# A change to a kernel

A Trainium2 kernel in raw Bass. Each change is traced through the code before it is run; then its result is given, and at the end why.

## The inputs

From the reference program:

~~~python
kernel_name = 'mk_cond_seq_d2_seqx_r8_2ebdb4'
~~~

The reference program's inputs, by name, type and shape:

~~~text
x: float32 [8, 128, 144]
cond_1152: float32 [8, 144]
L0_cond_W_qkv: float32 [144, 432]
L0_cond_b_qkv: float32 [432]
L0_cond_W_proj: float32 [144, 144]
L0_cond_b_proj: float32 [144]
L0_cond_W_fc1: float32 [144, 576]
L0_cond_b_fc1: float32 [576]
L0_cond_W_fc2: float32 [576, 144]
L0_cond_b_fc2: float32 [144]
L0_cond_W_ada: float32 [144, 864]
L0_cond_b_ada: float32 [864]
L1_cond_qkv_w: float32 [144, 432]
L1_cond_qkv_b: float32 [432]
L1_cond_out_w: float32 [144, 144]
L1_cond_out_b: float32 [144]
L1_cond_w1: float32 [144, 576]
L1_cond_b1: float32 [576]
L1_cond_w2: float32 [576, 144]
L1_cond_b2: float32 [144]
L1_cond_ada_w: float32 [144, 864]
L1_cond_ada_b: float32 [864]
~~~

## The kernel

This version passes the check below. Parts that the changes do not touch are left out, as marked.

~~~python
import concourse.bass as bass
from concourse import mybir
from contextlib import ExitStack
def dit_two_blocks(nc, x, cond_t, w_ada, w_qkv, w_proj, w_fc1, w_fc2, marks, out):
    F32 = mybir.dt.float32
    F32R = mybir.dt.float32r
    ALU = mybir.AluOpType
    ACT = mybir.ActivationFunctionType
    AX = mybir.AxisListType
    B, T, C = x.shape
    L = w_qkv.shape[0]
    P = 128
    H = 16
    D = C // H
    R = C - P
    F = w_fc1.shape[2]
    MT = -(-F // P)
    FR = F - (MT - 1) * P
    HP = P // 4
    G = H // 4
    GB = 4
    NG = B // GB
    BANK = 512
    HALF = H * T // 2
    EPS = 1e-6
    SCALE = 1.0 / 3.0
    ADA = 6 * C
    LO_R, HI_R, ONES, LO_A = C, C + R, C + 2 * R, 2 * P
    MAX_HI, MAX_LO = 3 * D, 3 * D + 1
    ctx = ExitStack()
    with ctx:
        def sb(name, shape, dt=F32):
            return ctx.enter_context(nc.sbuf_tensor(name, shape, dt))
        def sem(name):
            return ctx.enter_context(nc.semaphore(name))
        X = sb("X", [P, B, C])
        MOD1 = sb("MOD1", [P, B, 3 * C])
        MOD2 = sb("MOD2", [P, B, 3 * C])
        consts = sb("consts", [P, P + 1])
        ident, low_row = consts[:, 0:P], consts[:, P:P + 1]
        ident_r = sb("ident_r", [P, P], F32R)
        cT = sb("cT", [P, 2, B])
        ce = sb("ce", [P, 2, B])
        cr = sb("cr", [P, 2, B])
        cs = sb("cs", [P, 2, B])
        wada = sb("wada", [P, L, 2, ADA])
        ada = sb("ada", [B, L, ADA])
        raw_q = sb("raw_q", [P, 2, 3 * C])
        wq = sb("wq", [P, 3, 3 * C], F32R)
        raw_1 = sb("raw_1", [P, 2, MT * P])
        w1 = sb("w1", [P, 3, MT * P], F32R)
        split_hi = sb("split_hi", [P, MT * P], F32R)
        split_lo = sb("split_lo", [P, MT * P])
# ... lines 54 to 66 left out
        HS = sb("HS", [P, 2, 3 * P], F32R)
        HT = sb("HT", [P, 3, T], F32R)
        HTM = sb("HTM", [P, NG, 3, GB * T], F32R)
        QK = sb("QK", [P, 3, 2, H * HP], F32R)
        V = sb("V", [P, 4, H * HP])
        KT = sb("KT", [P, 2, G * T], F32R)
        Q1T = sb("Q1T", [P, 2, G * T], F32R)
        Q2T = sb("Q2T", [P, G * T], F32R)
        KBD = sb("KBD", [P, 3, G, 4 * T], F32R)
        nm = sb("nm", [P, H])
        Pr = sb("Pr", [P, H * T])
        OT = sb("OT", [P, G * T])
# ... lines 79 to 82 left out
        tmp2 = sb("tmp2", [P, 2, C])
        GE = sb("GE", [P, NG, MT, GB * T])
        S1 = ctx.enter_context(nc.psum_tensor("S1", [P, 2 * BANK], F32))
        S2 = ctx.enter_context(nc.psum_tensor("S2", [P, 2 * BANK], F32))
        b4, b5, b6, b7 = (ctx.enter_context(nc.psum_tensor(f"bank{i}", [P, BANK], F32)) for i in (4, 5, 6, 7))
        fc1_bank = [S1[:, 0:BANK], S1[:, BANK:], S2[:, 0:BANK], S2[:, BANK:]]
        ada_bank = [fc1_bank[0], b4, b5, b5]
        ada_dram = nc.dram_tensor("ada_scratch", (L, B, ADA), F32, kind="Internal").ap()
        x_in = [sem("x_first_in"), sem("x_rest_in")]
        const_in = sem("const_in")
        cond_in = sem("cond_in")
        wada_in = [sem(f"wada{i}_in") for i in range(2 * L)]
        wada_rest_in = [sem(f"wada{i}_rest_in") for i in range(L)]
        raw_q_in = sem("raw_q_in")
# ... lines 97 to 99 left out
        mod1_first = sem("mod1_first")
        mod1_first_mm = sem("mod1_first_mm")
        mod1_in = [sem(f"mod1_{b}_in") for b in (0, 2, 4)]
        mod2_in = [sem(f"mod2_{i}_in") for i in range(B // 2)]
        kbd_in = [sem(f"kbd{i}_in") for i in range(3)]
        out_done = sem("out_done")
        ada_out = [sem(f"ada{i}_out") for i in range(2 * L)]
        dve_step = sem("dve_step")
        pool_step = sem("pool_step")
        cleared = sem("cleared")
        pool_cleared = sem("pool_cleared")
        dve_cleared = sem("dve_cleared")
        silu_e = sem("silu_e")
        silu_done = sem("silu_done")
        ident_ready = sem("ident_ready")
        ada_mm = sem("ada_mm")
        ada_ready = sem("ada_ready")
# ... lines 117 to 124 left out
        h_ready = sem("h_ready")
# ... lines 126 to 157 left out
        def fc2_bank(l, b):
            return b7 if l == L - 1 and b % 2 else b4
        def s1_bank(b, half):
            return S2 if b == 0 and half == 1 else S1
        def heads(ap):
            return ap.rearrange("p (h r) -> p h r", r=HP)
        FIRST, LAST = -3, B + 1
        def norms(i):
            if i < B - 4:
                return [i + 3]
            return {B - 4: [B - 1, B], B: [i + 4, i + 5], B + 1: [i + 5]}.get(i, [i + 4])
        def transposes(i):
            return norms(i - 1) if i > FIRST else []
        block = ctx.enter_context(nc.Block())
        @block.sync
        def _(sp):
            def load(to, frm, s):
                sp.dma_start(to, frm).then_inc(s, 16)
            def load_split(raw, w, l, n, s):
                load(raw[:, 0, 0:n], w[l, 0:P, :], s)
                load(raw[0:w.shape[1] - P, 1, 0:n], w[l, P:, :], s)
            def load_ada(l, half):
                cols = slice(half * 3 * C, (half + 1) * 3 * C)
                load(wada[:, l, 0, cols], w_ada[l, 0:P, cols], wada_in[2 * l + half])
            def store_ada(l, half):
                cols = slice(half * 3 * C, (half + 1) * 3 * C)
                sp.wait_ge(ada_ready, 2 * l + half + 1)
                load(ada_dram[l, :, cols], ada[:, l, cols], ada_out[2 * l + half])
            def mods(l, b0, b1, half):
                return ada_dram[l, b0:b1, half * 3 * C:(half + 1) * 3 * C].partition_broadcast(P)
            def load_qkv(l):
                if l > 0:
                    sp.wait_ge(wq_ready, l)
                load_split(raw_q, w_qkv, l, 3 * C, raw_q_in)
            def load_proj(l):
                if l > 0:
                    sp.wait_ge(proj_done, B * l)
                load(wp[:, 0, :], w_proj[l, 0:P, :], wp_in)
                load(wp[0:R + 1, 1, :], w_proj[l, P:C + 1, :], wp_in)
            def load_fc1(l):
                if l > 0:
                    sp.wait_ge(w1_ready, l)
                load_split(raw_1, w_fc1, l, F, raw_1_in)
            def load_fc2(l):
                if l > 0:
                    sp.wait_ge(fc2_done, B * l)
                load(w2[:, 0:MT - 1, :], w_fc2[l, 0:(MT - 1) * P, :].rearrange("(m p) c -> p m c", p=P), w2_in)
                load(w2[0:FR + 1, MT - 1, :], w_fc2[l, (MT - 1) * P:F + 1, :], w2_in)
            def load_mod1(l):
                sp.wait_ge(ada_out[2 * l], 16)
                if l > 0:
                    sp.wait_ge(mul_done, B * (l - 1) + GB)
                for k, (b0, b1) in enumerate(((0, 2), (2, 4), (4, B))):
                    if l == 0 and k == 0:
                        continue
                    if l > 0 and b1 == B:
                        sp.wait_ge(mul_done, B * l)
                    load(MOD1[:, b0:b1, :], mods(l, b0, b1, 0), mod1_in[k])
            def load_mod2(l, pair):
                if pair == 0:
                    sp.wait_ge(ada_out[2 * l + 1], 16)
                if l > 0 and pair == 0:
                    sp.wait_ge(mul2_done, B * l)
                load(MOD2[:, 2 * pair:2 * pair + 2, :], mods(l, 2 * pair, 2 * pair + 2, 1), mod2_in[pair])
            load_ada(0, 0)
            sp.wait_ge(cleared, 1)
            load(cT[:, 0, :], cond_t[0:P, :], cond_in)
            load(cT[0:R, 1, :], cond_t[P:C, :], cond_in)
            load(wada[0:R + 1, 0, 1, :], w_ada[0, P:C + 1, :], wada_rest_in[0])
            load_ada(0, 1)
            load(X[:, 0, :], x[0, :, :], x_in[0])
            sp.wait_ge(cleared, 2)
            load_qkv(0)
            load(consts[:], marks, const_in)
            load(wada[0:R + 1, 1, 1, :], w_ada[1, P:C + 1, :], wada_rest_in[1])
            for half in range(2):
                load_ada(1, half)
            load(X[:, 1:B, :], x[1:B, :, :].rearrange("b t c -> t b c"), x_in[1])
            store_ada(0, 0)
            load_mod1(0)
            sp.wait_ge(cleared, 3)
            load_fc1(0)
            load_proj(0)
            def move_k(n):
                if n < 3:
                    sp.wait_ge(pool_cleared, n + 2)
                sp.wait_ge(kt_evac, n + 1)
                if n >= 3:
                    sp.wait_ge(s2_done[1], n - 2)
                for j in range(4):
                    r = slice(HP * j, HP * (j + 1))
                    load(KBD[r, n % 3, :, j * T:(j + 1) * T].bitcast(F32),
                         KT[r, n % 2, :].rearrange("p (g t) -> p g t", g=G).bitcast(F32), kbd_in[n % 3])
            for l in range(L):
                for b in range(B):
                    move_k(B * l + b)
                    if l == 0 and b == 1:
                        store_ada(0, 1)
                    if b == 2:
                        load_fc2(l)
                    if b >= 3 and b - 3 < B // 2:
                        load_mod2(l, b - 3)
                    if b == 5 and l + 1 < L:
                        load_qkv(l + 1)
                if l + 1 < L:
                    store_ada(l + 1, 0)
                    load_mod1(l + 1)
                    store_ada(l + 1, 1)
                    load_fc1(l + 1)
                    load_proj(l + 1)
            for b in range(B):
                sp.wait_ge(x2_done, B * (L - 1) + b + 1)
                load(out[b, :, :], X[:, b, :], out_done)
            sp.wait_ge(out_done, 16 * B)
        @block.gpsimd
        def _(pool):
            steps, masks = [0], [0]
            def link(ins):
                steps[0] += 1
                ins.then_inc(pool_step, 1)
                pool.wait_ge(pool_step, steps[0])
            def low_weights(l, part, raw, w, n, hi, ready):
                if part == 0:
                    pool.wait_ge(hi, 2 * l + 1)
                    nc.gpsimd.tensor_scalar(split_lo[:, 0:n], split_hi[:, 0:n].bitcast(F32), low_row, 1.0,
                                            ALU.mult, ALU.mult).then_inc(masked, 1)
                elif part == 1:
                    masks[0] += 1
# ... lines 286 to 291 left out
            def inv_std(q):
                pool.wait_ge(stats_done, q + 1)
                link(nc.gpsimd.tensor_scalar(veps[:, q % 2:q % 2 + 1], mv[:, q % 2, 1:2], 1.0, EPS, ALU.mult, ALU.add))
                nc.gpsimd.tensor_tensor(rstd[:, q % 2:q % 2 + 1], veps[:, q % 2:q % 2 + 1], mhalf[:],
                                        ALU.pow).then_inc(rstd_done, 1)
            def modulate(q, l, b):
                k = slice(q % 2, q % 2 + 1)
                pool.wait_ge(rstd_done, q + 1)
                link(nc.gpsimd.tensor_scalar(shift0[:, k], mv[:, q % 2, 0:1], rstd[:, k], -1.0, ALU.mult, ALU.mult))
                link(nc.gpsimd.tensor_scalar(h1[:], X[:, b, :], rstd[:, k], shift0[:, k], ALU.mult, ALU.add))
                if l == 0 and b < 2:
                    pool.wait_ge(mod1_first, b + 1)
                else:
                    pool.wait_ge(mod1_in[min(b // 2, 2)], 16 * l if b < 2 else 16 * (l + 1))
                link(nc.gpsimd.tensor_tensor(h2[:], h1[:], MOD1[:, b, C:2 * C], ALU.mult))
                nc.gpsimd.tensor_tensor(hf[:, q % 2, :], h2[:], MOD1[:, b, 0:C], ALU.add).then_inc(h_ready, 1)
            def low_part(q):
                hs, h = HS[:, q % 2, :], hf[:, q % 2, :]
# ... lines 310 to 313 left out
            def add_residual(n, b):
                pool.wait_ge(mul_done, n + 1)
                nc.gpsimd.tensor_tensor(X[:, b, :], X[:, b, :], tmp[:, n % 2, :], ALU.add).then_inc(x1_done, 1)
            def slot(l, i):
                q0, n = 2 * B * l, B * l + i
                for q in norms(i):
                    inv_std(q0 + q)
                    if q < B:
                        modulate(q0 + q, l, q)
                if 2 <= i < 5:
                    low_weights(l, i - 2, raw_1, w1, MT * P, w1_hi, w1_ready)
                if 6 <= i < 9 and l + 1 < L:
                    low_weights(l + 1, i - 6, raw_q, wq, 3 * C, wq_hi, wq_ready)
                for q in norms(i):
                    low_part(q0 + q)
                if 0 <= i - 2 < B:
                    add_residual(n - 2, i - 2)
# ... lines 331 to 349 left out
        def _(act):
            def high_weights(part, l, raw, w, n, arrived, hi):
                if part == 0:
                    act.wait_ge(arrived, 32 * (l + 1))
                    nc.scalar.copy(split_hi[:, 0:n], raw[:, 1, 0:n]).then_inc(hi, 1)
                else:
                    nc.scalar.copy(w[:, 0, 0:n], raw[:, 0, 0:n]).then_inc(hi, 1)
            def high_part(q):
                act.wait_ge(h_ready, q + 1)
                if q >= 2:
                    act.wait_ge(t1_done, q - 1)
                nc.scalar.copy(HS[:, q % 2, 0:C], hf[:, q % 2, :]).then_inc(hs_hi, 1)
            def evac_ht(q, n):
                act.wait_ge(t1_done, q + 1)
                if n > 0:
                    act.wait_ge(qkv_done, n)
                nc.scalar.copy(HT[:].rearrange("p k t -> p (k t)"), b5[:, 0:3 * T]).then_inc(ht_evac, 1)
            def split_qkv(n):
                act.wait_ge(qkv_done, n + 1)
                if n >= 3:
                    act.wait_ge(t3_done, n - 2)
                if n >= 4:
                    act.wait_ge(pv_done[1], n - 3)
                for k, slot in ((0, 0), (1, D)):
                    src = b5[:, k * C:(k + 1) * C].rearrange("p (h d) -> p h d", d=D)
                    dst = heads(QK[:, n % 3, k, :])[:, :, slot:slot + 2 * D].rearrange("p h (s d) -> p h s d", d=D)
                    nc.scalar.copy(dst, src.unsqueeze(2).broadcast_to([P, H, 2, D]))
                nc.scalar.copy(heads(V[:, n % 4, :])[:, :, 0:D],
                               b5[:, 2 * C:3 * C].rearrange("p (h d) -> p h d", d=D)).then_inc(split_done, 1)
            def evac_q1(n):
                act.wait_ge(tq_done, n + 1)
                if n >= 2:
                    act.wait_ge(s1_done[1], n - 1)
                nc.scalar.copy(Q1T[:, n % 2, :], b7[:]).then_inc(q1_evac, 1)
            def evac_q2(n):
                act.wait_ge(t3_done, n + 1)
                if n > 0:
                    act.wait_ge(s2_done[1], n)
                nc.scalar.copy(Q2T[:], b6[:]).then_inc(q2_evac, 1)
            def exp_half(n, half):
                act.wait_ge(s2_done[half], n + 1)
                if n > 0:
                    act.wait_ge(pv_done[half], n)
                nc.scalar.activation(Pr[:, half * HALF:(half + 1) * HALF], S2[:], ACT.Exp,
                                     scale=SCALE).then_inc(exp_done[half], 1)
            def evac_ot(n):
                act.wait_ge(pv_done[1], n + 1)
                if n > 0:
                    act.wait_ge(t4_done, n)
                nc.scalar.copy(OT[:], b7[:]).then_inc(ot_evac, 1)
            def evac_o(n):
                act.wait_ge(t5_done, n + 1)
                if n > 0:
                    act.wait_ge(proj_done, n)
                nc.scalar.copy(oT[:].rearrange("p k t -> p (k t)"), b4[:, 0:2 * T]).then_inc(o_evac, 1)
            def evac_htm(q, n):
                act.wait_ge(t1_done, q + 1)
                gg, g, c = n // GB, n // GB % NG, n % GB * T
                if gg >= NG:
                    act.wait_ge(fc1_done, MT * (gg - 1))
                nc.scalar.copy(HTM[:, g, :, c:c + T],
                               b5[:, 0:3 * T].rearrange("p (k t) -> p k t", k=3)).then_inc(ht_evac, 1)
            def gelu(gg, g, m):
                act.wait_ge(fc1_done, MT * gg + m + 1)
                if gg >= NG:
                    act.wait_ge(fc2_done, GB * (gg - 1))
                rows = P if m < MT - 1 else FR
                nc.scalar.activation(GE[0:rows, g, m, :], fc1_bank[(MT * g + m) % 4][0:rows, :],
                                     ACT.Gelu_apprx_tanh).then_inc(gelu_done, 1)
            def finish_ada(l, half):
                act.wait_ge(ada_mm, 2 * l + half + 1)
                for k in range(3):
                    cols = slice((3 * half + k) * C, (3 * half + k + 1) * C)
                    last = nc.scalar.activation(ada[:, l, cols], ada_bank[2 * l + half][0:B, k * C:(k + 1) * C],
                                                ACT.Copy, bias=float(k == 1))
                last.then_inc(ada_ready, 1)
            def slot(l, i):
                q0, n0 = 2 * B * l, B * l
                for q in transposes(i)[0:1]:
                    if q < B:
                        evac_ht(q0 + q, n0 + q)
                    else:
                        evac_htm(q0 + q, n0 + q - B)
                if i == LAST:
                    nc.scalar.activation(table[:], mhalf[:], ACT.Gelu_apprx_tanh)
                if l == 0 and i == -2:
                    act.wait_ge(mod1_first_mm, 2)
                    nc.scalar.copy(MOD1[:, 1, :], b7[:, 0:3 * C]).then_inc(mod1_first, 1)
                if 0 <= i + 1 < B:
                    evac_q1(n0 + i + 1)
                if i in (1, 2):
                    high_weights(i - 1, l, raw_1, w1, MT * P, raw_1_in, w1_hi)
                if i in (6, 7) and l + 1 < L:
                    if i == 6:
                        act.wait_ge(qkv_done, n0 + B)
                    high_weights(i - 6, l + 1, raw_q, wq, 3 * C, raw_q_in, wq_hi)
                if 0 <= i - 1 < B:
                    exp_half(n0 + i - 1, 0)
                if 0 <= i + 2 < B:
                    split_qkv(n0 + i + 2)
                if l + 1 < L and B - 1 <= i <= B:
                    finish_ada(l + 1, i - B + 1)
                if 0 <= i - 2 < B:
                    evac_o(n0 + i - 2)
                for q in norms(i):
                    high_part(q0 + q)
                if i == 0:
                    nc.scalar.activation(table[:], mhalf[:], ACT.Exp)
                if 0 <= i - 1 < B:
                    exp_half(n0 + i - 1, 1)
                if 0 <= i < B:
                    evac_q2(n0 + i)
                if 0 <= i - 1 < B:
                    evac_ot(n0 + i - 1)
                for q in transposes(i)[1:]:
                    evac_htm(q0 + q, n0 + q - B)
                if i == LAST:
                    for m in range(3):
                        gelu(NG * l, 0, m)
            act.wait_ge(cond_in, 32)
            nc.scalar.activation(ce[:], cT[:], ACT.Exp, scale=-1.0).then_inc(silu_e, 1)
            for part in range(2):
                high_weights(part, 0, raw_q, wq, 3 * C, raw_q_in, wq_hi)
            act.wait_ge(mod1_first_mm, 1)
            for k in range(3):
                cols = slice(k * C, (k + 1) * C)
                last = nc.scalar.activation(MOD1[:, 0, cols], b6[:, cols], ACT.Copy, bias=float(k == 1))
            last.then_inc(mod1_first, 1)
            act.wait_ge(dve_cleared, 1)
            slot(0, FIRST)
            finish_ada(0, 0)
            act.wait_ge(dve_cleared, 2)
            act.wait_ge(pool_cleared, 1)
            for i in (-2, -1):
                slot(0, i)
            for l in range(L):
                for i in range(LAST + 1):
                    slot(l, i)
                    if l == 0 and i == 0:
                        finish_ada(0, 1)
                q0, n0 = 2 * B * l + B, B * l
                gelu(NG * l, 0, 3)
                high_part(q0 + B - 1)
                gelu(NG * l, 0, 4)
                evac_htm(q0 + B - 2, n0 + B - 2)
                evac_htm(q0 + B - 1, n0 + B - 1)
# ... lines 496 to 500 left out
        def _(dve):
            steps = [0]
            def link(ins):
                steps[0] += 1
                ins.then_inc(dve_step, 1)
                dve.wait_ge(dve_step, steps[0])
            def norm_stats(q, b):
                if q >= 2:
                    dve.wait_ge(h_ready, q - 1)
                link(nc.vector.bn_stats(bst[:, q % 2, :], X[:, b, :]))
                nc.vector.bn_aggr(mv[:, q % 2, :], bst[:, q % 2, :]).then_inc(stats_done, 1)
            def scale_mlp(q, l, b):
                dve.wait_ge(stats_done, q + 1)
                dve.wait_ge(mod2_in[b // 2], 16 * (l + 1))
                nc.vector.scalar_tensor_tensor(out=h1m[:, q % 2, :], in0=X[:, b, :], scalar=mv[:, q % 2, 0:1],
                                               in1=MOD2[:, b, C:2 * C],
                                               op0=ALU.subtract, op1=ALU.mult).then_inc(scaled, 1)
            def shift_mlp(q, l, b):
                dve.wait_ge(scaled, B * l + b + 1)
                dve.wait_ge(rstd_done, q + 1)
                dve.wait_ge(hs_lo, q - 1)
                nc.vector.scalar_tensor_tensor(out=hf[:, q % 2, :], in0=h1m[:, q % 2, :], scalar=rstd[:, q % 2:q % 2 + 1],
                                               in1=MOD2[:, b, 0:C],
                                               op0=ALU.mult, op1=ALU.add).then_inc(h_ready, 1)
            def modulate_first():
                dve.wait_ge(stats_done, 1)
                dve.wait_ge(mod1_first, 1)
                link(nc.vector.scalar_tensor_tensor(out=h1m[:, 0, :], in0=X[:, 0, :], scalar=mv[:, 0, 0:1],
                                                    in1=MOD1[:, 0, C:2 * C],
                                                    op0=ALU.subtract, op1=ALU.mult))
                dve.wait_ge(rstd_done, 1)
                nc.vector.scalar_tensor_tensor(out=hf[:, 0, :], in0=h1m[:, 0, :], scalar=rstd[:, 0:1],
                                               in1=MOD1[:, 0, 0:C],
                                               op0=ALU.mult, op1=ALU.add).then_inc(h_ready, 1)
            def low_part(q):
                hs, h = HS[:, q % 2, :], hf[:, q % 2, :]
# ... lines 537 to 558 left out
            def evac_kt(n):
                dve.wait_ge(tk_done, n + 1)
                if n >= 2:
                    dve.wait_ge(kbd_in[(n - 2) % 3], 64 * ((n - 2) // 3 + 1))
                nc.vector.tensor_copy(KT[:, n % 2, :], b6[:]).then_inc(kt_evac, 1)
            def neg_max(b, n, half):
                dve.wait_ge(s1_done[half], n + 1)
# ... lines 566 to 589 left out
            def residual2(l, b):
                n = B * l + b
                dve.wait_ge(fc2_done, n + 1)
                nc.vector.tensor_tensor(tmp2[:, n % 2, :], fc2_bank(l, b)[:, 0:C], MOD2[:, b, 2 * C:3 * C],
                                        ALU.mult).then_inc(mul2_done, 1)
                dve.wait_ge(mul2_done, n + 1)
                nc.vector.tensor_tensor(X[:, b, :], X[:, b, :], tmp2[:, n % 2, :], ALU.add).then_inc(x2_done, 1)
            def stats(l, q):
                n = B * l
                if q >= B:
                    dve.wait_ge(x1_done, n + q - B + 1)
                elif l == 0:
                    dve.wait_ge(x_in[min(q, 1)], 16)
                else:
                    dve.wait_ge(x2_done, n - B + q + 1)
                norm_stats(2 * B * l + q, q % B)
            def slot(l, i):
                q0, n = 2 * B * l, B * l + i
                if l > 0 and i < 0:
                    residual2(l - 1, i + 4)
                if 0 <= i + 1 < B:
                    evac_kt(n + 1)
                if 0 <= i < B:
                    neg_max(i, n, 0)
                if l > 0 and i == 1:
                    residual2(l - 1, GB + 2)
                if 0 <= i - 2 < B:
                    normalise(n - 2)
                for q in norms(i):
                    if q >= B:
                        scale_mlp(q0 + q, l, q - B)
                        shift_mlp(q0 + q, l, q - B)
                if 0 <= i < B:
                    neg_max(i, n, 1)
                    split_max(n)
                if l > 0 and i == 0:
                    residual2(l - 1, GB)
                if 0 <= i + 2 < B:
                    low_qk(n + 2)
                if l > 0 and i in (0, 1):
                    residual2(l - 1, GB + 2 * i + 1)
                if 0 <= i - 2 < B:
                    gate(n - 2, i - 2)
                for q in norms(i + 1) if i < LAST else [2 * B - 1]:
                    stats(l, q)
            nc.vector.memset(cT[:], 0.0).then_inc(cleared, 1)
            nc.vector.memset(raw_q[:, 1, :], 0.0).then_inc(cleared, 1)
            nc.vector.memset(cs[:, 1, :], 1.0)
            nc.vector.memset(raw_1[:], 0.0).then_inc(cleared, 1)
            link(nc.vector.memset(HS[:].bitcast(F32), 0.0))
            nc.vector.memset(HS[:, :, ONES:ONES + 2].bitcast(F32), 1.0).then_inc(dve_cleared, 1)
            dve.wait_ge(cond_in, 32)
            dve.wait_ge(silu_e, 1)
            link(nc.vector.tensor_scalar_add(ce[:], ce[:], 1.0))
            link(nc.vector.reciprocal(cr[:], ce[:]))
            for r, k in ((P, 0), (R, 1)):
                last = nc.vector.tensor_tensor(cs[0:r, k, :], cT[0:r, k, :], cr[0:r, k, :], ALU.mult)
            last.then_inc(silu_done, 1)
            nc.vector.memset(QK[:, :, 0, :].bitcast(F32), 0.0)
            stats(0, 0)
            link(nc.vector.memset(QK[:, :, 1, :].bitcast(F32), 0.0))
            for third in range(3):
                last = nc.vector.memset(heads(QK[:, third, 1, :])[:, :, MAX_HI:MAX_LO + 1].bitcast(F32), 1.0)
            last.then_inc(dve_cleared, 1)
            modulate_first()
            dve.wait_ge(const_in, 16)
            nc.vector.tensor_copy(ident_r[:], ident).then_inc(ident_ready, 1)
            low_weights_first()
            link(nc.vector.memset(o[:], 0.0))
# ... lines 659 to 674 left out
        def _(pe):
            def transpose_h(q):
                pe.wait_ge(hs_lo, q + 1)
                for k in range(3):
                    last = nc.tensor.transpose(b5[:, k * T:(k + 1) * T].bitcast(F32R),
                                               HS[:, q % 2, k * P:(k + 1) * P], ident_r[:])
                last.then_inc(t1_done, 1)
            def qkv(l, b, q, n):
                if b == 0:
                    pe.wait_ge(wq_ready, l + 1)
                pe.wait_ge(ht_evac, q + 1)
                pairs = ((0, 0), (0, 1), (1, 2), (2, 0))
                for k, (h, w) in enumerate(pairs):
                    last = nc.tensor.matmul(b5[:, 0:3 * C], HT[:, h, :], wq[:, w, :], start=(k == 0), stop=(k == 3))
                last.then_inc(qkv_done, 1)
# ... lines 690 to 710 left out
            def scores_for_max(b, n, half):
                if n == 0 and half == 0:
                    pe.wait_ge(ada_ready, 1)
                elif b == 0 and half == 0:
                    pe.wait_ge(gelu_done, MT * NG * (n // B))
                if half == 0:
                    pe.wait_ge(kbd_in[n % 3], 64 * (n // 3 + 1))
                    pe.wait_ge(q1_evac, n + 1)
                    if n > 0:
                        pe.wait_ge(max_done[1], n)
                elif b > 0:
                    pe.wait_ge(max_done[0], n + 1)
                for k in range(2):
                    g = 2 * half + k
                    last = nc.tensor.matmul(s1_bank(b, half)[:, k * BANK:(k + 1) * BANK], Q1T[:, n % 2, g * T:(g + 1) * T],
                                            KBD[:, n % 3, g, :], start=True, stop=True)
                last.then_inc(s1_done[half], 1)
            def transpose_q2(b, n):
                pe.wait_ge(nm_done, n + 1)
                pe.wait_ge(kt_evac, n + 2 if b + 1 < B else n + 1)
                for g in range(G):
                    last = nc.tensor.transpose(b6[:, g * T:(g + 1) * T].bitcast(F32R),
                                               QK[:, n % 3, 0, g * P:(g + 1) * P], ident_r[:])
                last.then_inc(t3_done, 1)
# ... lines 735 to 748 left out
            def values(b, n, half):
                pe.wait_ge(exp_done[half], n + 1)
                if half == 0:
                    if b + 2 < B:
                        pe.wait_ge(q1_evac, n + 3)
                    elif n > 0:
                        pe.wait_ge(ot_evac, n)
                for h in range(half * H // 2, (half + 1) * H // 2):
                    g, j = h // 4, h % 4
                    last = nc.tensor.matmul(b7[HP * j:HP * (j + 1), g * T:(g + 1) * T],
                                            V[:, n % 4, HP * h:HP * (h + 1)], Pr[:, h * T:(h + 1) * T],
                                            start=True, stop=True)
                last.then_inc(pv_done[half], 1)
            def transpose_ot(l, b, n):
                pe.wait_ge(ot_evac, n + 1)
                if b > 0:
                    pe.wait_ge(mul_done, n)
                elif l > 0:
                    pe.wait_ge(mul2_done, n)
                else:
                    pe.wait_ge(ada_ready, 2)
                for g in range(G):
                    last = nc.tensor.transpose(b4[:, g * T:(g + 1) * T], OT[:, g * T:(g + 1) * T], ident)
                last.then_inc(t4_done, 1)
            def transpose_o(n):
                pe.wait_ge(norm_done, n + 1)
                for k in range(2):
                    last = nc.tensor.transpose(b4[:, k * T:(k + 1) * T], o[:, k * P:(k + 1) * P], ident)
                last.then_inc(t5_done, 1)
# ... lines 778 to 785 left out
            def fc1(l, g, m):
                k = MT * g + m
                if m == 0:
                    pe.wait_ge(ht_evac, 2 * B * l + B + GB * (g + 1))
                    pe.wait_ge(w1_ready, l + 1)
                if k >= 4:
                    pe.wait_ge(gelu_done, MT * NG * l + k - 3)
                elif k == 0:
                    pe.wait_ge(max_done[1], B * (l + 1))
                elif k == 2:
                    pe.wait_ge(exp_done[1], B * (l + 1))
                pairs = ((0, 0), (0, 2), (1, 0), (2, 1))
                for s, (w, h) in enumerate(pairs):
                    last = nc.tensor.matmul(fc1_bank[k % 4], w1[:, w, m * P:(m + 1) * P], HTM[:, g, h, :],
                                            start=(s == 0), stop=(s == 3))
                last.then_inc(fc1_done, 1)
            def fc2(l, b, n):
                g = b // GB
                if b == 0:
                    pe.wait_ge(w2_in, 32 * (l + 1))
                    pe.wait_ge(mul_done, n + B)
                elif l < L - 1:
                    pe.wait_ge(mul2_done, n)
                elif b >= 2:
                    pe.wait_ge(mul2_done, n - 1)
                c = (b % GB) * T
                for m in range(MT):
                    if b % GB == 0:
                        pe.wait_ge(gelu_done, MT * (NG * l + g) + m + 1)
                    rows = P if m < MT - 1 else FR + 1
                    last = nc.tensor.matmul(fc2_bank(l, b)[:, 0:C], GE[0:rows, g, m, c:c + T], w2[0:rows, m, :],
                                            start=(m == 0), stop=(m == MT - 1))
                last.then_inc(fc2_done, 1)
            def ada_product(out, l, half, low, high):
                cols = slice(3 * C * half, 3 * C * (half + 1))
                pe.wait_ge(wada_in[2 * l + half], 16)
                pe.wait_ge(wada_rest_in[l], 16)
                nc.tensor.matmul(out, low, wada[:, l, 0, cols], start=True, stop=False)
                return nc.tensor.matmul(out, high, wada[0:R + 1, l, 1, cols], start=False, stop=True)
            def ada_columns(l, half):
                ada_product(ada_bank[2 * l + half][0:B, 0:3 * C], l, half, cs[:, 0, :],
                            cs[0:R + 1, 1, :]).then_inc(ada_mm, 1)
            def slot(l, i):
                q0, n = 2 * B * l, B * l + i
                if 0 <= i + 1 < B:
                    transpose_k(l, i + 1, n + 1)
                for q in transposes(i)[0:1]:
                    if 1 <= q <= B:
                        pe.wait_ge(lo_done, n - i + q)
                    elif q > 0 or l > 0:
                        pe.wait_ge(ht_evac, q0 + q)
                    if l + 1 < L and i >= B:
                        pe.wait_ge(ada_ready, 2 * l + i - B + 3)
                    transpose_h(q0 + q)
                if 0 < i < B:
                    scores_for_max(i, n, 0)
                if 0 <= i + 1 < B:
                    transpose_q(i + 1, n + 1)
                if l > 0 and i in (-2, -1):
                    fc1(l - 1, 1, i + 4)
                if l == 0 and i == -2:
                    pe.wait_ge(ada_ready, 1)
                    nc.tensor.matmul(b7[:, 0:3 * C], ident[0:B, 1:2].broadcast_to([B, P]), ada[:, 0, 0:3 * C],
                                     start=True, stop=True).then_inc(mod1_first_mm, 1)
                if l > 0 and i == 1:
                    fc2(l - 1, GB + 2, n - 1 - B + GB + 2)
                if i == 0:
                    scores_for_max(i, n, 0)
                    scores_for_max(i, n, 1)
                if i <= 0 and 0 <= i + 2 < B:
# ... lines 856 to 864 left out
                if 0 < i < B:
                    scores_for_max(i, n, 1)
                if i == B:
                    fc1(l, 0, 0)
                if i > 0 and 0 <= i + 2 < B:
                    qkv(l, i + 2, q0 + i + 2, n + 2)
                if l + 1 < L and B - 1 <= i <= B:
                    pe.wait_ge(ht_evac, q0 + i + 4)
                    ada_columns(l + 1, i - B + 1)
                if 0 <= i - 2 < B:
                    transpose_o(n - 2)
                if 0 <= i - 1 < B:
                    scores_less_max(i - 1, n - 1, 1)
                    values(i - 1, n - 1, 0)
                if 0 <= i < B:
                    transpose_q2(i, n)
                if n == 0:
                    ada_columns(0, 1)
                if l > 0 and i in (0, 1):
                    fc2(l - 1, GB + 2 * i + 1, n - i - B + GB + 2 * i + 1)
                if i >= B:
                    fc1(l, 0, 1 if i == B else 3)
                if 0 <= i - 2 < B:
                    project(l, i - 2, n - 2)
                for q in transposes(i)[1:]:
                    pe.wait_ge(lo_done, n - i + B)
                    pe.wait_ge(ht_evac, q0 + q)
                    transpose_h(q0 + q)
                if 0 <= i - 1 < B:
                    values(i - 1, n - 1, 1)
            pe.wait_ge(silu_done, 1)
            ada_product(b6[:, 0:3 * C], 0, 0, cs[:, 0, 0:1].broadcast_to([P, P]),
                        cs[0:R + 1, 1, 0:1].broadcast_to([R + 1, P])).then_inc(mod1_first_mm, 1)
            ada_columns(0, 0)
            pe.wait_ge(ident_ready, 1)
            slot(0, -2)
            slot(0, -1)
            for l in range(L):
                for i in range(LAST + 1):
                    slot(l, i)
# ... lines 905 to 926 left out
def kernel(**inputs):
# ... lines 928 to 930 left out
    from concourse.bass_utils import run_bass_kernel_spmd as run
    def by_layer(names, rows):
        return np.stack([np.concatenate(rows(np.asarray(inputs[w]), np.asarray(inputs[b])[None, :])) for w, b in names])
    def plain(w, b):
        return [w, b]
    def stacked(w, b):
        return [w, w[128:], w[128:], b, b]
    x = np.ascontiguousarray(inputs["x"])
    rest = x.shape[2] - 128
    marks = np.zeros((128, 129), np.float32)
    marks[:, 0:128] = np.eye(128, dtype=np.float32)
    marks[2 * rest:3 * rest, 128] = 1.0
    marks[3 * rest + 1, 128] = 1.0
    arrays = {
        "x": x,
        "cond_t": np.ascontiguousarray(np.asarray(inputs["cond_1152"]).T),
        "w_ada": by_layer([("L0_cond_W_ada", "L0_cond_b_ada"), ("L1_cond_ada_w", "L1_cond_ada_b")], plain),
        "w_qkv": by_layer([("L0_cond_W_qkv", "L0_cond_b_qkv"), ("L1_cond_qkv_w", "L1_cond_qkv_b")], stacked),
        "w_proj": by_layer([("L0_cond_W_proj", "L0_cond_b_proj"), ("L1_cond_out_w", "L1_cond_out_b")], plain),
        "w_fc1": by_layer([("L0_cond_W_fc1", "L0_cond_b_fc1"), ("L1_cond_w1", "L1_cond_b1")], stacked),
        "w_fc2": by_layer([("L0_cond_W_fc2", "L0_cond_b_fc2"), ("L1_cond_w2", "L1_cond_b2")], plain),
        "marks": marks,
    }
    nc = bacc.Bacc("TRN2", target_bir_lowering=False, num_devices=1)
    aps = {k: nc.dram_tensor(f"in_{k}", a.shape, mb.dt.from_np(a.dtype), kind="ExternalInput").ap()
           for k, a in arrays.items()}
    out = nc.dram_tensor("out_x", x.shape, mb.dt.from_np(x.dtype), kind="ExternalOutput").ap()
# ... lines 958 to 961 left out
~~~

## The check

Each version is built for the chip and then run in the instruction-level simulator with its race detector on. The run must end, and the outputs must be finite and agree with the reference within bounds. A version can fail by a data race, a semaphore race, a deadlock, NaN or inf, wrong values, a read of memory that it has not written, or a refusal by the build. The simulator fills memory that was never written with NaN and refuses most reads of bytes that still belong to an earlier tile.

## Change 1, to the kernel above

~~~diff
--- before.py
+++ after.py
@@ -25,6 +25,7 @@
     EPS = 1e-6
     SCALE = 1.0 / 3.0
     ADA = 6 * C
+    AC = ADA // 4
     LO_R, HI_R, ONES, LO_A = C, C + R, C + 2 * R, 2 * P
     MAX_HI, MAX_LO = 3 * D, 3 * D + 1
     ctx = ExitStack()
@@ -42,9 +43,9 @@
         cT = sb("cT", [P, 2, B])
         ce = sb("ce", [P, 2, B])
         cr = sb("cr", [P, 2, B])
-        cs = sb("cs", [P, 2, B])
+        cs = sb("cs", [P, 2, HP])
         wada = sb("wada", [P, L, 2, ADA])
-        ada = sb("ada", [B, L, ADA])
+        ada = sb("ada", [P, L, AC])
         raw_q = sb("raw_q", [P, 2, 3 * C])
         wq = sb("wq", [P, 3, 3 * C], F32R)
         raw_1 = sb("raw_1", [P, 2, MT * P])
@@ -86,8 +87,8 @@
         S2 = ctx.enter_context(nc.psum_tensor("S2", [P, 2 * BANK], F32))
         b4, b5, b6, b7 = (ctx.enter_context(nc.psum_tensor(f"bank{i}", [P, BANK], F32)) for i in (4, 5, 6, 7))
         fc1_bank = [S1[:, 0:BANK], S1[:, BANK:], S2[:, 0:BANK], S2[:, BANK:]]
-        ada_bank = [fc1_bank[0], b4, b5, b5]
-        ada_dram = nc.dram_tensor("ada_scratch", (L, B, ADA), F32, kind="Internal").ap()
+        ada_bank = [fc1_bank[0], b5]
+        ada_dram = nc.dram_tensor("ada_scratch", (L, HP, ADA), F32, kind="Internal").ap()
         x_in = [sem("x_first_in"), sem("x_rest_in")]
         const_in = sem("const_in")
         cond_in = sem("cond_in")
@@ -103,7 +104,7 @@
         mod2_in = [sem(f"mod2_{i}_in") for i in range(B // 2)]
         kbd_in = [sem(f"kbd{i}_in") for i in range(3)]
         out_done = sem("out_done")
-        ada_out = [sem(f"ada{i}_out") for i in range(2 * L)]
+        ada_out = [sem(f"ada{i}_out") for i in range(L)]
         dve_step = sem("dve_step")
         pool_step = sem("pool_step")
         cleared = sem("cleared")
@@ -179,12 +180,12 @@
             def load_ada(l, half):
                 cols = slice(half * 3 * C, (half + 1) * 3 * C)
                 load(wada[:, l, 0, cols], w_ada[l, 0:P, cols], wada_in[2 * l + half])
-            def store_ada(l, half):
-                cols = slice(half * 3 * C, (half + 1) * 3 * C)
-                sp.wait_ge(ada_ready, 2 * l + half + 1)
-                load(ada_dram[l, :, cols], ada[:, l, cols], ada_out[2 * l + half])
-            def mods(l, b0, b1, half):
-                return ada_dram[l, b0:b1, half * 3 * C:(half + 1) * 3 * C].partition_broadcast(P)
+            def store_ada(l):
+                sp.wait_ge(ada_ready, l + 1)
+                load(ada_dram[l, :, :].rearrange("b (g c) -> g b c", g=4), ada[:, l, :], ada_out[l])
+            def load_mods(mod, l, b0, b1, half, s):
+                load(mod[:, b0:b1, :],
+                     ada_dram[l, b0:b1, half * 3 * C:(half + 1) * 3 * C].partition_broadcast(P), s)
             def load_qkv(l):
                 if l > 0:
                     sp.wait_ge(wq_ready, l)
@@ -204,7 +205,7 @@
                 load(w2[:, 0:MT - 1, :], w_fc2[l, 0:(MT - 1) * P, :].rearrange("(m p) c -> p m c", p=P), w2_in)
                 load(w2[0:FR + 1, MT - 1, :], w_fc2[l, (MT - 1) * P:F + 1, :], w2_in)
             def load_mod1(l):
-                sp.wait_ge(ada_out[2 * l], 16)
+                sp.wait_ge(ada_out[l], 16)
                 if l > 0:
                     sp.wait_ge(mul_done, B * (l - 1) + GB)
                 for k, (b0, b1) in enumerate(((0, 2), (2, 4), (4, B))):
@@ -212,28 +213,26 @@
                         continue
                     if l > 0 and b1 == B:
                         sp.wait_ge(mul_done, B * l)
-                    load(MOD1[:, b0:b1, :], mods(l, b0, b1, 0), mod1_in[k])
+                    load_mods(MOD1, l, b0, b1, 0, mod1_in[k])
             def load_mod2(l, pair):
-                if pair == 0:
-                    sp.wait_ge(ada_out[2 * l + 1], 16)
                 if l > 0 and pair == 0:
                     sp.wait_ge(mul2_done, B * l)
-                load(MOD2[:, 2 * pair:2 * pair + 2, :], mods(l, 2 * pair, 2 * pair + 2, 1), mod2_in[pair])
+                load_mods(MOD2, l, 2 * pair, 2 * pair + 2, 1, mod2_in[pair])
             load_ada(0, 0)
             sp.wait_ge(cleared, 1)
             load(cT[:, 0, :], cond_t[0:P, :], cond_in)
             load(cT[0:R, 1, :], cond_t[P:C, :], cond_in)
-            load(wada[0:R + 1, 0, 1, :], w_ada[0, P:C + 1, :], wada_rest_in[0])
+            load(wada[0:R + 2, 0, 1, :], w_ada[0, P:, :], wada_rest_in[0])
             load_ada(0, 1)
             load(X[:, 0, :], x[0, :, :], x_in[0])
             sp.wait_ge(cleared, 2)
             load_qkv(0)
             load(consts[:], marks, const_in)
-            load(wada[0:R + 1, 1, 1, :], w_ada[1, P:C + 1, :], wada_rest_in[1])
+            load(wada[0:R + 2, 1, 1, :], w_ada[1, P:, :], wada_rest_in[1])
             for half in range(2):
                 load_ada(1, half)
             load(X[:, 1:B, :], x[1:B, :, :].rearrange("b t c -> t b c"), x_in[1])
-            store_ada(0, 0)
+            store_ada(0)
             load_mod1(0)
             sp.wait_ge(cleared, 3)
             load_fc1(0)
@@ -251,8 +250,6 @@
             for l in range(L):
                 for b in range(B):
                     move_k(B * l + b)
-                    if l == 0 and b == 1:
-                        store_ada(0, 1)
                     if b == 2:
                         load_fc2(l)
                     if b >= 3 and b - 3 < B // 2:
@@ -260,9 +257,8 @@
                     if b == 5 and l + 1 < L:
                         load_qkv(l + 1)
                 if l + 1 < L:
-                    store_ada(l + 1, 0)
+                    store_ada(l + 1)
                     load_mod1(l + 1)
-                    store_ada(l + 1, 1)
                     load_fc1(l + 1)
                     load_proj(l + 1)
             for b in range(B):
@@ -318,6 +314,7 @@
                 q0, n = 2 * B * l, B * l + i
                 for q in norms(i):
                     inv_std(q0 + q)
+                for q in norms(i):
                     if q < B:
                         modulate(q0 + q, l, q)
                 if 2 <= i < 5:
@@ -416,13 +413,9 @@
                 rows = P if m < MT - 1 else FR
                 nc.scalar.activation(GE[0:rows, g, m, :], fc1_bank[(MT * g + m) % 4][0:rows, :],
                                      ACT.Gelu_apprx_tanh).then_inc(gelu_done, 1)
-            def finish_ada(l, half):
-                act.wait_ge(ada_mm, 2 * l + half + 1)
-                for k in range(3):
-                    cols = slice((3 * half + k) * C, (3 * half + k + 1) * C)
-                    last = nc.scalar.activation(ada[:, l, cols], ada_bank[2 * l + half][0:B, k * C:(k + 1) * C],
-                                                ACT.Copy, bias=float(k == 1))
-                last.then_inc(ada_ready, 1)
+            def finish_ada(l):
+                act.wait_ge(ada_mm, l + 1)
+                nc.scalar.copy(ada[:, l, :], ada_bank[l][:, 0:AC]).then_inc(ada_ready, 1)
             def slot(l, i):
                 q0, n0 = 2 * B * l, B * l
                 for q in transposes(i)[0:1]:
@@ -447,8 +440,8 @@
                     exp_half(n0 + i - 1, 0)
                 if 0 <= i + 2 < B:
                     split_qkv(n0 + i + 2)
-                if l + 1 < L and B - 1 <= i <= B:
-                    finish_ada(l + 1, i - B + 1)
+                if l + 1 < L and i == B - 1:
+                    finish_ada(l + 1)
                 if 0 <= i - 2 < B:
                     evac_o(n0 + i - 2)
                 for q in norms(i):
@@ -471,13 +464,10 @@
             for part in range(2):
                 high_weights(part, 0, raw_q, wq, 3 * C, raw_q_in, wq_hi)
             act.wait_ge(mod1_first_mm, 1)
-            for k in range(3):
-                cols = slice(k * C, (k + 1) * C)
-                last = nc.scalar.activation(MOD1[:, 0, cols], b6[:, cols], ACT.Copy, bias=float(k == 1))
-            last.then_inc(mod1_first, 1)
+            nc.scalar.copy(MOD1[:, 0, :], b6[:, 0:3 * C]).then_inc(mod1_first, 1)
             act.wait_ge(dve_cleared, 1)
             slot(0, FIRST)
-            finish_ada(0, 0)
+            finish_ada(0)
             act.wait_ge(dve_cleared, 2)
             act.wait_ge(pool_cleared, 1)
             for i in (-2, -1):
@@ -485,8 +475,6 @@
             for l in range(L):
                 for i in range(LAST + 1):
                     slot(l, i)
-                    if l == 0 and i == 0:
-                        finish_ada(0, 1)
                 q0, n0 = 2 * B * l + B, B * l
                 gelu(NG * l, 0, 3)
                 high_part(q0 + B - 1)
@@ -634,6 +622,7 @@
                     stats(l, q)
             nc.vector.memset(cT[:], 0.0).then_inc(cleared, 1)
             nc.vector.memset(raw_q[:, 1, :], 0.0).then_inc(cleared, 1)
+            nc.vector.memset(cs[:, 0, :], 0.0)
             nc.vector.memset(cs[:, 1, :], 1.0)
             nc.vector.memset(raw_1[:], 0.0).then_inc(cleared, 1)
             link(nc.vector.memset(HS[:].bitcast(F32), 0.0))
@@ -643,7 +632,7 @@
             link(nc.vector.tensor_scalar_add(ce[:], ce[:], 1.0))
             link(nc.vector.reciprocal(cr[:], ce[:]))
             for r, k in ((P, 0), (R, 1)):
-                last = nc.vector.tensor_tensor(cs[0:r, k, :], cT[0:r, k, :], cr[0:r, k, :], ALU.mult)
+                last = nc.vector.tensor_tensor(cs[0:r, k, 0:B], cT[0:r, k, :], cr[0:r, k, :], ALU.mult)
             last.then_inc(silu_done, 1)
             nc.vector.memset(QK[:, :, 0, :].bitcast(F32), 0.0)
             stats(0, 0)
@@ -765,8 +754,6 @@
                     pe.wait_ge(mul_done, n)
                 elif l > 0:
                     pe.wait_ge(mul2_done, n)
-                else:
-                    pe.wait_ge(ada_ready, 2)
                 for g in range(G):
                     last = nc.tensor.transpose(b4[:, g * T:(g + 1) * T], OT[:, g * T:(g + 1) * T], ident)
                 last.then_inc(t4_done, 1)
@@ -816,15 +803,16 @@
                     last = nc.tensor.matmul(fc2_bank(l, b)[:, 0:C], GE[0:rows, g, m, c:c + T], w2[0:rows, m, :],
                                             start=(m == 0), stop=(m == MT - 1))
                 last.then_inc(fc2_done, 1)
-            def ada_product(out, l, half, low, high):
-                cols = slice(3 * C * half, 3 * C * (half + 1))
-                pe.wait_ge(wada_in[2 * l + half], 16)
+            def ada_columns(l):
+                for half in range(2):
+                    pe.wait_ge(wada_in[2 * l + half], 16)
                 pe.wait_ge(wada_rest_in[l], 16)
-                nc.tensor.matmul(out, low, wada[:, l, 0, cols], start=True, stop=False)
-                return nc.tensor.matmul(out, high, wada[0:R + 1, l, 1, cols], start=False, stop=True)
-            def ada_columns(l, half):
-                ada_product(ada_bank[2 * l + half][0:B, 0:3 * C], l, half, cs[:, 0, :],
-                            cs[0:R + 1, 1, :]).then_inc(ada_mm, 1)
+                for k, rows in enumerate((P, R + 2)):
+                    for g in range(4):
+                        last = nc.tensor.matmul(ada_bank[l][HP * g:HP * (g + 1), 0:AC], cs[0:rows, k, :],
+                                                wada[0:rows, l, k, AC * g:AC * (g + 1)],
+                                                start=(k == 0), stop=(k == 1))
+                last.then_inc(ada_mm, 1)
             def slot(l, i):
                 q0, n = 2 * B * l, B * l + i
                 if 0 <= i + 1 < B:
@@ -834,8 +822,8 @@
                         pe.wait_ge(lo_done, n - i + q)
                     elif q > 0 or l > 0:
                         pe.wait_ge(ht_evac, q0 + q)
-                    if l + 1 < L and i >= B:
-                        pe.wait_ge(ada_ready, 2 * l + i - B + 3)
+                    if l + 1 < L and i == B:
+                        pe.wait_ge(ada_ready, l + 2)
                     transpose_h(q0 + q)
                 if 0 < i < B:
                     scores_for_max(i, n, 0)
@@ -845,8 +833,11 @@
                     fc1(l - 1, 1, i + 4)
                 if l == 0 and i == -2:
                     pe.wait_ge(ada_ready, 1)
-                    nc.tensor.matmul(b7[:, 0:3 * C], ident[0:B, 1:2].broadcast_to([B, P]), ada[:, 0, 0:3 * C],
-                                     start=True, stop=True).then_inc(mod1_first_mm, 1)
+                    for g in range(2):
+                        row = HP * g + 1
+                        last = nc.tensor.matmul(b7[:, AC * g:AC * (g + 1)], ident[:, row:row + 1].broadcast_to([P, P]),
+                                                ada[:, 0, :], start=True, stop=True)
+                    last.then_inc(mod1_first_mm, 1)
                 if l > 0 and i == 1:
                     fc2(l - 1, GB + 2, n - 1 - B + GB + 2)
                 if i == 0:
@@ -868,9 +859,9 @@
                     fc1(l, 0, 0)
                 if i > 0 and 0 <= i + 2 < B:
                     qkv(l, i + 2, q0 + i + 2, n + 2)
-                if l + 1 < L and B - 1 <= i <= B:
+                if l + 1 < L and i == B - 1:
                     pe.wait_ge(ht_evac, q0 + i + 4)
-                    ada_columns(l + 1, i - B + 1)
+                    ada_columns(l + 1)
                 if 0 <= i - 2 < B:
                     transpose_o(n - 2)
                 if 0 <= i - 1 < B:
@@ -878,8 +869,6 @@
                     values(i - 1, n - 1, 0)
                 if 0 <= i < B:
                     transpose_q2(i, n)
-                if n == 0:
-                    ada_columns(0, 1)
                 if l > 0 and i in (0, 1):
                     fc2(l - 1, GB + 2 * i + 1, n - i - B + GB + 2 * i + 1)
                 if i >= B:
@@ -893,9 +882,13 @@
                 if 0 <= i - 1 < B:
                     values(i - 1, n - 1, 1)
             pe.wait_ge(silu_done, 1)
-            ada_product(b6[:, 0:3 * C], 0, 0, cs[:, 0, 0:1].broadcast_to([P, P]),
-                        cs[0:R + 1, 1, 0:1].broadcast_to([R + 1, P])).then_inc(mod1_first_mm, 1)
-            ada_columns(0, 0)
+            pe.wait_ge(wada_in[0], 16)
+            pe.wait_ge(wada_rest_in[0], 16)
+            for k, rows in enumerate((P, R + 2)):
+                last = nc.tensor.matmul(b6[:, 0:3 * C], cs[0:rows, k, 0:1].broadcast_to([rows, P]),
+                                        wada[0:rows, 0, k, 0:3 * C], start=(k == 0), stop=(k == 1))
+            last.then_inc(mod1_first_mm, 1)
+            ada_columns(0)
             pe.wait_ge(ident_ready, 1)
             slot(0, -2)
             slot(0, -1)
@@ -936,6 +929,12 @@
     def stacked(w, b):
         return [w, w[128:], w[128:], b, b]
     x = np.ascontiguousarray(inputs["x"])
+    channels = x.shape[2]
+    ones = np.zeros((1, 6 * channels), np.float32)
+    for scale in (1, 4):
+        ones[:, scale * channels:(scale + 1) * channels] = 1.0
+    def with_ones(w, b):
+        return [w, b, ones]
     rest = x.shape[2] - 128
     marks = np.zeros((128, 129), np.float32)
     marks[:, 0:128] = np.eye(128, dtype=np.float32)
@@ -944,7 +943,7 @@
     arrays = {
         "x": x,
         "cond_t": np.ascontiguousarray(np.asarray(inputs["cond_1152"]).T),
-        "w_ada": by_layer([("L0_cond_W_ada", "L0_cond_b_ada"), ("L1_cond_ada_w", "L1_cond_ada_b")], plain),
+        "w_ada": by_layer([("L0_cond_W_ada", "L0_cond_b_ada"), ("L1_cond_ada_w", "L1_cond_ada_b")], with_ones),
         "w_qkv": by_layer([("L0_cond_W_qkv", "L0_cond_b_qkv"), ("L1_cond_qkv_w", "L1_cond_qkv_b")], stacked),
         "w_proj": by_layer([("L0_cond_W_proj", "L0_cond_b_proj"), ("L1_cond_out_w", "L1_cond_out_b")], plain),
         "w_fc1": by_layer([("L0_cond_W_fc1", "L0_cond_b_fc1"), ("L1_cond_w1", "L1_cond_b1")], stacked),
~~~

### Trace

1. The hunks in order:
   - Constant `AC = ADA // 4`.
   - `cs` widens to HP columns and `ada` becomes [P, L, AC].
   - `ada_bank` becomes S1's first bank and `b5`; the DRAM scratch gets HP rows; `ada_out` has L semaphores.
   - SP: `store_ada(l)` once per layer, `load_mods`, no `ada_out` wait in `load_mod2`, and `wada` rest loads of R + 2 rows.
   - Pool `slot`: `inv_std` for every q of the slot first, then `modulate`.
   - ACT: one-copy `finish_ada(l)` and a plain copy for MOD1 batch 0.
   - DVE: memset of `cs[:, 0, :]`, and the product goes to columns 0:B.
   - PE: `transpose_ot` loses `ada_ready` 2; `ada_columns(l)` uses four column groups; `ada_ready` and `ada_mm` counts change; the `b7` matmul becomes two; `ada_columns(0, 1)` goes.
   - Host: `with_ones`.

2. Sizes. HP = 32 and H = 16. SCALE 1/3 suggests D = 9, hence C = 144, R = 16, ADA = 864, AC = 216 and 3C = 432 = 2·AC. G·T fills a 512 bank, so T = 128. GB = 4 with NG = B // GB and `mod1_in` thirds (0,2),(2,4),(4,B) fit B = 8. `cs` grows by 192 bytes per partition while `ada` shrinks.

3. Are all operands of the new `ada_columns` written? `cs[:, 0, :]` and `cs[:, 1, :]` are memset on all 128 rows, then columns 0:8 receive silu. The last product's `silu_done` follows these on the DVE queue, with linked waits in between. `wada` rows 0:18 are loaded from `w_ada[l, P:, :]`, which has R + 2 = 18 rows. Rows 16 and 17 of `cs[:, 1]` are ones, so the bias and the extra row are both added. The extra row is 1 in columns C:2C and 4C:5C, matching the removed `bias=float(k == 1)` in both halves. The arithmetic agrees.

4. Do four `start=True` matmuls in one bank clear each other? Outputs are partitions 32g to 32g+31, and the k = 0 pass opens all four before k = 1 closes them. The Trainium skill's PSUM page says `first_mm` clears the bank only on the quadrants written, so the groups are independent. Column starts 0/32/64/96 are legal, and AC = 216 fits a bank. All of [:, 0:216] is written before `finish_ada` reads it.

5. MOD1 batch 1 through `b7`: g = 0 selects row 1 and g = 1 row 33, each with AC columns, giving 432. The unused rows of `ada` are finite, so K = 128 sums bring no NaN. The second `start=True` clears bits and not data, and neither group accumulates later.

6. Bank and count changes. Layer 1 uses `b5` in slot 7, after `ht_evac` ≥ 11, which is the evacuation of q = 10. The next `b5` writer, `transpose_h(11)` in slot 8, waits `ada_ready` ≥ 2, reached by `finish_ada(1)`. Since `b4` no longer holds ada output, the dropped wait in `transpose_ot` has nothing left to protect. `load_mod2` follows `load_mod1(l)` on SP, whose `ada_out[l]` ≥ 16 wait covers the whole layer.

7. `store_ada`: the destination is [4, 32, 216] and the source is [128, 216], with equal element counts and the same order. Whether the builder insists on equal shapes is not shown, so no verdict rests on it.

8. Pool reorder. `norms(4)` = [7, 8] is the two-element case that mixes an attention q with an MLP q. Before, the order was `inv_std(7)`, `modulate(7)`, `inv_std(8)`. Now it is `inv_std(7)`, `inv_std(8)`, `modulate(7)`. Can this deadlock? `inv_std(8)` waits `stats_done` ≥ 9. DVE issues `stats(0, 8)` at the end of slot 3, needing `x1_done` ≥ 1 (Pool slot 2) and, in `norm_stats`, `h_ready` ≥ 7 (q = 6, Pool slot 3). Both precede, so there is no cycle. `rstd` columns 1 and 0 are distinct, and column 0's last Pool reader, `modulate(6)`, is linked.

9. What else relied on the old order? `h_ready` has two kinds of producer: Pool's `modulate(7)` ends in `.then_inc(h_ready, 1)`, and DVE's `shift_mlp(8)` also does `.then_inc(h_ready, 1)`. The intended numbering is 8 for q = 7 and 9 for q = 8. Previously `shift_mlp(8)` waited `rstd_done` ≥ 9, whose ninth increment came from `inv_std(8)`, behind `modulate(7)` on Pool. That ordered the h increments. Now the ninth increment comes before `modulate(7)` even starts.

10. Does another printed wait restore it? `shift_mlp(8)` waits `scaled` ≥ 1 (DVE's own), `rstd_done` ≥ 9, and `hs_lo` ≥ q - 1 = 7, meaning low parts 0 to 6. The low part of q = 7 would be count 8. `scale_mlp` waits `stats_done` ≥ 9 and `mod2_in[0]` ≥ 16, which SP loads after `move_k(3)`, unrelated to q = 7. Earlier in DVE slot 4, `evac_kt(5)` concerns k of batch 5, and `neg_max` waits `s1_done[0]` ≥ 5 for batch 4. PE's slot 4 transposes q = 6, not 7. The bodies of `normalise` and the tail of `neg_max` are left out, but their printed callers handle batches 2 and 4. The `h_ready` ≥ 8 wait of `norm_stats(9)` comes only at the end of the DVE slot. Nothing printed restores the order.

11. Consequence. ACT's `high_part(7)` waits `h_ready` ≥ 8. From 7, either `modulate(7)` or `shift_mlp(8)` can supply the eighth increment. If DVE wins, ACT copies `hf[:, 1, :]` while Pool still has to write q = 7 there. Pool has three linked operations and one final operation left after `inv_std(8)`, whereas DVE needs one operation after `rstd_done` reaches 9. Layer 1 repeats this with q0 = 16. At `norms(8)` = [12, 13] both are MLP elements on DVE, so the order there stays.

12. Weighing. The adaptive-layer rewrite closes in every place checked. The reordered Pool loop leaves two unordered increments of `h_ready` from different engines, either of which can meet one wait. The unordered access to `hf` is its consequence. A detector should meet the ambiguous wait first, so the forecast is a semaphore race, with a data race on `hf` as the next candidate.

Verdict before the run: it fails with a semaphore race (chance of passing: 10 in 100).

### Result

The version failed with a semaphore race.

~~~text
SemaphoreRace: Activation (I-822) waits for semaphore $147 h_ready >= 8, which can be met by Pool (I-366) (incremented it to 8) and also by DVE (I-1479) (incremented it to 9): on hardware the wait may pass after either.
~~~

## Trying a fix

Steps 9 to 11 found it: Activation's `h_ready` >= 8 is `high_part(7)`, Pool's increment to 8 ends `modulate(7)`, DVE's to 9 ends `shift_mlp(8)`. A repair must order the second after the first; a wait in `shift_mlp` does so and keeps the hoisted `inv_std`.

~~~diff
--- before.py
+++ after.py
@@ -506,4 +506,5 @@
             def shift_mlp(q, l, b):
                 dve.wait_ge(scaled, B * l + b + 1)
+                dve.wait_ge(h_ready, q)
                 dve.wait_ge(rstd_done, q + 1)
                 dve.wait_ge(hs_lo, q - 1)
~~~

`shift_mlp(8)` now waits for `h_ready` 8, so its increment follows the increments that `high_part(7)` counts; q = 24 in layer 1 is covered by the same line. `modulate(7)` needs `rstd_done` 8 and `mod1_in[2]`, neither of which waits for `shift_mlp(8)`, so no cycle appears. Later MLP elements find their count already supplied by DVE. The remaining risk is a fault in the adaptive-layer rewrite that this race hid. Chance of passing: 88 in 100.

The patched version passed the check.

The run confirms that one wait clears the race, but the patched version was not run on a chip. The patch cures the fault: `shift_mlp(8)` again follows `modulate(7)`, and so does its counterpart in layer 1. The hoisted `inv_std` stays. Given up is the overlap of `shift_mlp(8)` with `modulate(7)`. The sentence that a repair must order the second increment after the first was too strict: DVE's increment would also be safe if it were ordered after the wait in `high_part(7)`. The adaptive-layer hunks passed together, and no run tested any of them alone.

## Why change 1 failed

The deciding rule, which the message applies, is this: a wait must not be open to an increment that can meet it in place of one it counts and is ordered neither after the wait nor after the increments it counts. In the kernel before the change, `inv_std(8)` stood behind `modulate(7)` on Pool, so `rstd_done` carried that order to DVE.

A chip could be harmed (not run): the engines run independently, so ACT could copy `hf[:, 1, :]` before Pool writes it. DVE's `norm_stats(9)` could likewise overwrite `mv` too early.

The trace in hindsight. The forecast was right, and by the right cause. Step 9 decided it; step 10 checked that no printed wait restores the order.

Step 9 overstates one point: "the ninth increment comes before `modulate(7)` even starts". `inv_std(8)` is only issued first. Its last operation is not linked, and `modulate(7)` waits for `rstd_done` 8, so its first operation may begin earlier on some Q7 cores.

The result settles the doubt of step 7, whether the build accepts `store_ada`: the simulation was reached. The data race on `hf` that step 12 named as the next candidate was not reported in the patched version. Step 2's D = 9 was inferred from SCALE, and step 10 leaned on callers of left-out bodies.

To carry over. When a loop on one engine is split so that a semaphore is raised earlier, check whether its waiters on another engine also relied on the work formerly issued before it, above all where both engines increment one shared counter.
